# A change to a kernel

A Trainium2 kernel in raw Bass. Each change is traced through the code before it is run; then its result is given, and at the end why.

## The inputs

From the reference program:

~~~python
kernel_name = 'mk_dlrm_tower_d1_rec_r8_38ba11'
~~~

The reference program's inputs, by name, type and shape:

~~~text
r_dense_proj: float32 [2048, 128]
ids: int32 [2048, 26]
tbl_0: float32 [1250, 128]
tbl_1: float32 [125000, 128]
tbl_2: float32 [12500, 128]
tbl_3: float32 [12500, 128]
tbl_4: float32 [1000, 128]
tbl_5: float32 [12500, 128]
tbl_6: float32 [1250, 128]
tbl_7: float32 [1250, 128]
tbl_8: float32 [1000, 128]
tbl_9: float32 [1250, 128]
tbl_10: float32 [1000, 128]
tbl_11: float32 [12500, 128]
tbl_12: float32 [1000, 128]
tbl_13: float32 [1000, 128]
tbl_14: float32 [1250, 128]
tbl_15: float32 [12500, 128]
tbl_16: float32 [1250, 128]
tbl_17: float32 [12500, 128]
tbl_18: float32 [1250, 128]
tbl_19: float32 [1250, 128]
tbl_20: float32 [12500, 128]
tbl_21: float32 [1000, 128]
tbl_22: float32 [12500, 128]
tbl_23: float32 [1250, 128]
tbl_24: float32 [1250, 128]
tbl_25: float32 [1000, 128]
W_top1: float32 [607, 512]
b_top1: float32 [512]
W_top2: float32 [512, 256]
b_top2: float32 [256]
W_top3: float32 [256, 1]
~~~

## The kernel

This version passes the check below.

~~~python
import concourse.bass as bass
from concourse import mybir
from contextlib import ExitStack
import numpy as np
N_TABLES = 26
N_MATRIX = 8
def lookup_order(sizes):
    smallest = sorted(range(len(sizes)), key=lambda f: (sizes[f], f))[:N_MATRIX]
    return [f for f in range(len(sizes)) if f not in smallest] + smallest
def pair_rows(first_row, order):
    vector = [0] + [1 + f for f in order]
    n_vec = len(vector)
    rows, cols = np.triu_indices(n_vec, k=1)
    place = np.zeros((n_vec, n_vec), dtype=np.int64)
    place[rows, cols] = np.arange(len(rows))
    place[cols, rows] = np.arange(len(rows))
    return np.array([first_row + place[vector[n], vector[(n + k) % n_vec]]
                     for n in range(n_vec) for k in range(1, n_vec // 2 + 1)])
def dlrm_tower(nc, dense, ids_gather, ids_matrix, gather_tables, matrix_tables,
               w1_dense, w1_pairs, w1_again, b1, w2, b2, w3, y):
    fp32 = mybir.dt.float32
    fp32r = mybir.dt.float32r
    ALU = mybir.AluOpType
    ACT = mybir.ActivationFunctionType
    P = 128
    B, D = dense.shape
    NGT = len(gather_tables)
    NMT = len(matrix_tables)
    NT_ = 1 + NGT
    NV = NT_ + NMT
    PITCH = 32
    KD = NV // 2
    NC = 3
    KP = NV * KD // NC
    Q = 32
    NQ = P // Q
    U = 2
    UB = U * P
    TURNS = B // UB
    G4 = 4
    NG = -(-NT_ // G4)
    MG = -(-NMT // 2)
    KV = 125
    CV = [t.shape[0] // KV for t in matrix_tables]
    RING = 3
    EARLY = RING
    H1 = w1_dense.shape[1]
    H2 = w2.shape[1]
    C1, C2 = H1 // P, H2 // P
    assert all(t.shape[0] % KV == 0 for t in matrix_tables)
    groups = [list(range(g * G4, min(NT_, (g + 1) * G4))) for g in range(NG)]
    gathers = [len([v for v in g if v > 0]) for g in groups]
    ctx = ExitStack()
    with ctx:
        def sb(name, shape, dt=fp32):
            return ctx.enter_context(nc.sbuf_tensor(name, shape, dt))
        def pb(name, shape):
            return ctx.enter_context(nc.psum_tensor(name, shape, fp32))
        def sem(name):
            return ctx.enter_context(nc.semaphore(name))
        index = [sb(f"index{u}", [P, NGT], mybir.dt.int32) for u in range(U)]
        rows = [sb(f"rows{u}", [P, NT_ * D]) for u in range(U)]
        vecs = [sb(f"vecs{u}", [D, P, NV]) for u in range(U)]
        ids_early = sb("ids_early", [KV, EARLY, UB], mybir.dt.int32)
        ids_late = sb("ids_late", [KV, NMT - EARLY, UB], mybir.dt.int32)
        row_no = sb("row_no", [KV, 1], mybir.dt.int32)
        row_nof = sb("row_nof", [KV, 1])
        select = [sb(f"select{i}", [KV, max(CV[i::RING]), UB], fp32r) for i in range(RING)]
        staged = sb("staged", [P, 2 * max(CV) * D])
        RAW = max(CV) * D
        raw_at = [staged[0:KV, 0:RAW], staged[0:KV, RAW:2 * RAW],
                  rows[1][0:KV, D:D + CV[2] * D], rows[1][0:KV, D + CV[2] * D:D + (CV[2] + CV[3]) * D]]
        RAW_OF = [0, 1, 2, 3] + [m % 2 for m in range(4, NMT)]
        def table_raw(m):
            return raw_at[RAW_OF[m]][:, 0:CV[m] * D].rearrange("p (c d) -> p c d", d=D)
        table_hi = [sb(f"table_hi{m}", [KV, CV[m], D], fp32r) for m in range(NMT)]
        table_lo = [sb(f"table_lo{m}", [KV, CV[m], D], fp32r) for m in range(NMT)]
        GRAM = (NV + KD) * PITCH
        gram_b = sb("gram_b", [P, U * GRAM])
        assert C1 * UB + C2 * UB + U * NV * KD <= 2 * max(CV) * D
        h1_t = staged[:, 0:C1 * UB].rearrange("p (c b) -> p c b", b=UB)
        h2_t = staged[:, C1 * UB:(C1 + C2) * UB].rearrange("p (c b) -> p c b", b=UB)
        pairs_b = [staged[:, (C1 + C2) * UB + u * NV * KD:(C1 + C2) * UB + (u + 1) * NV * KD]
                   for u in range(U)]
        pairs_hi = sb("pairs_hi", [KP, NC, UB], fp32r)
        pairs_lo = sb("pairs_lo", [KP, NC, UB], fp32r)
        dense_hi = sb("dense_hi", [D, UB], fp32r)
        dense_lo = sb("dense_lo", [D, UB], fp32r)
        h1_hi = sb("h1_hi", [P, C1, UB], fp32r)
        h1_lo = sb("h1_lo", [P, C1, UB], fp32r)
        y_row = sb("y_row", [1, UB])
        ident = sb("ident", [P, P])
        w1d = sb("w1d", [D, H1])
        w1e = sb("w1e", [D, H1])
        assert NC * H1 + C1 * H2 <= U * GRAM
        w1p = gram_b[0:KP, 0:NC * H1].rearrange("p (c n) -> p c n", n=H1)
        w2s = gram_b[:, NC * H1:NC * H1 + C1 * H2].rearrange("p (c n) -> p c n", n=H2)
        w1s_hi = sb("w1s_hi", [D, H1], fp32r)
        w1s_lo = sb("w1s_lo", [D, H1], fp32r)
        w1p_hi = sb("w1p_hi", [KP, NC, H1], fp32r)
        w1p_lo = sb("w1p_lo", [KP, NC, H1], fp32r)
        w2_hi = sb("w2_hi", [P, C1, H2], fp32r)
        w2_lo = sb("w2_lo", [P, C1, H2], fp32r)
        w3s = sb("w3s", [P, C2])
        b1s = sb("b1s", [P, C1])
        b2s = sb("b2s", [P, C2])
        vec_ps = [pb(f"vec_ps{i}", [P, 512]) for i in range(3)]
        gram_ps = pb("gram_ps", [P, Q * PITCH])
        pair_ps = vec_ps[2]
        h1_ps = pb("h1_ps", [P, C1, UB])
        h2_ps = pb("h2_ps", [P, C2, UB])
        index_in = [sem(f"index_in{u}") for u in range(U)]
        dense_in = [sem(f"dense_in{u}") for u in range(U)]
        early_in = sem("early_in")
        late_in = sem("late_in")
        table_in = [sem(f"table_in{i}") for i in range(4)]
        gathered = [[sem(f"gathered{u}_{g}") for g in range(NG)] for u in range(U)]
        tiles_begun = sem("tiles_begun")
        weights_in = sem("weights_in")
        ident_zero = sem("ident_zero")
        ident_ready = sem("ident_ready")
        row_no_made = sem("row_no_made")
        row_no_ready = sem("row_no_ready")
        hi_ready = sem("hi_ready")
        lo_ready = sem("lo_ready")
        w1_summed = sem("w1_summed")
        weights_hi = sem("weights_hi")
        weights_lo = sem("weights_lo")
        ids_ahead = sem("ids_ahead")
        gram_cleared = sem("gram_cleared")
        selected = sem("selected")
        looked_up = sem("looked_up")
        looked_kept = sem("looked_kept")
        vec_made = sem("vec_made")
        kept_act = sem("kept_act")
        kept_dve = sem("kept_dve")
        gram_made = sem("gram_made")
        gram_kept = sem("gram_kept")
        pairs_picked = sem("pairs_picked")
        pairs_made = sem("pairs_made")
        pairs_high = sem("pairs_high")
        pairs_low = sem("pairs_low")
        dense_high = sem("dense_high")
        dense_low = sem("dense_low")
        h1_made = sem("h1_made")
        h1_kept = sem("h1_kept")
        h1_high = sem("h1_high")
        h1_low = sem("h1_low")
        h2_made = sem("h2_made")
        h2_kept = sem("h2_kept")
        y_made = sem("y_made")
        y_kept = sem("y_kept")
        y_out = sem("y_out")
        T_PER_TURN = U * NG
        LOOKED = [("M", g) for g in range(MG)]
        LOOKED_FIRST = LOOKED
        LOOKED_LATER = LOOKED[:2] + [("X", U - 1 - U)] + LOOKED[2:]
        T_FIRST = [("T", k) for k in range(NG)]
        T_SECOND = [("T", k) for k in range(NG, T_PER_TURN)]
        USUAL = LOOKED_LATER + T_FIRST + T_SECOND + [("X", 0)]
        IN_FIRST_TURN = LOOKED_FIRST + T_FIRST + T_SECOND + [("X", 0)]
        IN_LAST_TURN = LOOKED_LATER + T_FIRST + [("X", 0)] + T_SECOND + [("X", U - 1)]
        def bank_of(user):
            kind, n = user
            return {"M": n % 2, "T": n % 3, "X": 2}[kind]
        def by_act(k):
            return k % 2 == 0
        def groups_kept(engine_is_act, k):
            return len([i for i in range(k + 1) if by_act(i) == engine_is_act])
        PER_ACT = groups_kept(True, T_PER_TURN - 1)
        PER_DVE = groups_kept(False, T_PER_TURN - 1)
        def wait_emptied(pe, turn, user, turns_ago):
            kind, n = user
            if kind == "M":
                pe.wait_ge(looked_kept, turn * MG + (n + 1 - turns_ago * MG))
            elif kind == "X":
                pe.wait_ge(pairs_high, turn * U + (n + 1 - turns_ago * U))
                pe.wait_ge(pairs_low, turn * U + (n + 1 - turns_ago * U))
            elif by_act(n):
                pe.wait_ge(kept_act, turn * PER_ACT + (groups_kept(True, n) - turns_ago * PER_ACT))
            else:
                pe.wait_ge(kept_dve, turn * PER_DVE + (groups_kept(False, n) - turns_ago * PER_DVE))
        def wait_bank(pe, turn, user, first, last=False):
            users = IN_FIRST_TURN if first else IN_LAST_TURN if last else USUAL
            before = [x for x in users[:users.index(user)] if bank_of(x) == bank_of(user)]
            if before:
                wait_emptied(pe, turn, before[-1], 0)
            elif not first:
                wait_emptied(pe, turn, [x for x in USUAL if bank_of(x) == bank_of(user)][-1], 1)
        block = ctx.enter_context(nc.Block())
        ids_g = ids_gather.rearrange("(t p) f -> t p f", p=P)
        dense_rows = dense.rearrange("(t p) d -> t p d", p=P)
        y_rows = y.rearrange("(t b) o -> t o b", b=UB)
        ROUNDS = TURNS - 1 + U
        ALL = slice(0, UB)
        TILE = [slice(u * P, (u + 1) * P) for u in range(U)]
        ids_m = ids_matrix.rearrange("f (t b) -> t f b", b=UB)
        def on_all(turn, lo, hi):
            return ids_m[turn, lo:hi, :].rearrange("f (o b) -> o f b", o=1).broadcast_to([KV, hi - lo, UB])
        @block.sync
        def _(sp):
            for u in range(U):
                sp.dma_start(index[u][:, :], ids_g[u, :, :]).then_inc(index_in[u], 16)
            sp.dma_start(ids_early[:, :, :], on_all(0, 0, EARLY)).then_inc(early_in, 16)
            for m in range(NMT):
                if m >= 4:
                    sp.wait_ge(lo_ready, max(n for n in range(m) if RAW_OF[n] == RAW_OF[m]) + 1)
                sp.dma_start(table_raw(m),
                             matrix_tables[m].rearrange("(c k) d -> k c d", k=KV)).then_inc(table_in[RAW_OF[m]], 16)
                if m == 3:
                    sp.dma_start(ids_late[:, :, :], on_all(0, EARLY, NMT)).then_inc(late_in, 16)
                    for u in range(U):
                        sp.dma_start(rows[u][:, 0:D], dense_rows[u, :, :]).then_inc(dense_in[u], 16)
            with sp.Fori(1, TURNS) as i:
                sp.wait_ge(selected, (i - 1) * NMT + EARLY)
                sp.dma_start(ids_early[:, :, :], on_all(i, 0, EARLY)).then_inc(early_in, 16)
                sp.wait_ge(selected, i * NMT)
                sp.dma_start(ids_late[:, :, :], on_all(i, EARLY, NMT)).then_inc(late_in, 16)
                for u in range(U):
                    sp.wait_ge(vec_made, (i * U + (u - U + 1)) * NG)
                    sp.dma_start(index[u][:, :], ids_g[i * U + u, :, :]).then_inc(index_in[u], 16)
                    sp.dma_start(rows[u][:, 0:D], dense_rows[i * U + u, :, :]).then_inc(dense_in[u], 16)
        @block.gpsimd
        def _(pool):
            nc.gpsimd.iota(row_no[:, :], pattern=[[0, 1]], base=0, channel_multiplier=1).then_inc(row_no_made, 1)
            nc.gpsimd.memset(ident[:, :], 0.0).then_inc(ident_zero, 1)
            pool.wait_ge(ident_zero, 1)
            nc.gpsimd.affine_select(out=ident[:, :], in_=ident[:, :], compare_op=ALU.not_equal, fill=1.0, base=0,
                                    pattern=[[-1, P]], channel_multiplier=1).then_inc(ident_ready, 1)
            def gather_tile(turn, u, first):
                if not first:
                    pool.wait_ge(vec_made, (turn * U + (u - U + 1)) * NG)
                pool.wait_ge(index_in[u], (turn + 1) * 16)
                pool.sem_inc(tiles_begun, 1)
                for g in range(NG):
                    for v in groups[g]:
                        if v > 0:
                            nc.gpsimd.indirect_dma_start(
                                out=rows[u][:, v * D:(v + 1) * D], out_offset=None, in_=gather_tables[v - 1][:, :],
                                in_offset=bass.IndirectOffsetOnAxis(ap=index[u][:, v - 1:v], axis=0),
                            ).then_inc(gathered[u][g], 16)
            gather_tile(0, 0, True)
            pool.wait_ge(lo_ready, 4)
            gather_tile(0, 1, True)
            with pool.Fori(1, TURNS) as i:
                for u in range(U):
                    gather_tile(i, u, False)
        @block.tensor
        def _(pe):
            def look_up(turn, group, first):
                wait_bank(pe, turn, ("M", group), first)
                for m in range(2 * group, min(2 * group + 2, NMT)):
                    if first:
                        pe.wait_ge(hi_ready, m + 1)
                        pe.wait_ge(lo_ready, m + 1)
                    pe.wait_ge(selected, turn * NMT + (m + 1))
                    out = vec_ps[bank_of(("M", group))][:, (m % 2) * UB:(m % 2 + 1) * UB]
                    for c in range(CV[m]):
                        nc.tensor.matmul(out, table_hi[m][:, c, :], select[m % RING][:, c, :], start=c == 0, stop=False)
                        last = nc.tensor.matmul(out, table_lo[m][:, c, :], select[m % RING][:, c, :], start=False,
                                                stop=c == CV[m] - 1)
                    last.then_inc(looked_up, 1)
            def tile_vectors(turn, u, first, last_turn=False):
                for g in range(NG):
                    if g == 0:
                        pe.wait_ge(dense_in[u], (turn + 1) * 16)
                    pe.wait_ge(gathered[u][g], (turn + 1) * (16 * gathers[g]))
                    mine = ("T", u * NG + g)
                    wait_bank(pe, turn, mine, first, last_turn)
                    for k, v in enumerate(groups[g]):
                        last = nc.tensor.transpose(vec_ps[bank_of(mine)][:, k * P:(k + 1) * P],
                                                   rows[u][:, v * D:(v + 1) * D], ident[:, :])
                    last.then_inc(vec_made, 1)
            def tile_gram(turn, u, first):
                pe.wait_ge(kept_act, turn * PER_ACT + groups_kept(True, u * NG + NG - 1))
                pe.wait_ge(kept_dve, turn * PER_DVE + groups_kept(False, u * NG + NG - 1))
                pe.wait_ge(looked_kept, (turn + 1) * MG)
                if not (first and u == 0):
                    pe.wait_ge(gram_kept, turn * U + u)
                for j in range(Q):
                    for q in range(NQ):
                        mine = vecs[u][:, q * Q + j, :]
                        last = nc.tensor.matmul(gram_ps[q * Q:q * Q + NV, j * PITCH:j * PITCH + NV], mine, mine,
                                                start=True, stop=True)
                last.then_inc(gram_made, 1)
            def tile_pairs(turn, tile, first, last_turn=False):
                u = tile % U
                pe.wait_ge(pairs_picked, turn * U + (tile + 1))
                wait_bank(pe, turn, ("X", tile), first, last_turn)
                for c in range(NC):
                    last = nc.tensor.transpose(pair_ps[0:KP, c * P:(c + 1) * P], pairs_b[u][:, c * KP:(c + 1) * KP],
                                               ident[:, :])
                last.then_inc(pairs_made, 1)
            def products(out, w_hi, w_lo, x_hi, x_lo, start, stop):
                nc.tensor.matmul(out, w_hi, x_lo, start=start, stop=False)
                nc.tensor.matmul(out, w_lo, x_hi, start=False, stop=False)
                return nc.tensor.matmul(out, w_hi, x_hi, start=False, stop=stop)
            def layer1(rnd, cols, tiles, first):
                for part in (pairs_high, pairs_low, dense_high, dense_low):
                    pe.wait_ge(part, tiles)
                if not first:
                    pe.wait_ge(h1_kept, rnd * C1)
                for o in range(C1):
                    out, rows_o = h1_ps[:, o, cols], slice(o * P, (o + 1) * P)
                    products(out, w1s_hi[:, rows_o], w1s_lo[:, rows_o], dense_hi[:, cols], dense_lo[:, cols], True, False)
                    for c in range(NC):
                        last = products(out, w1p_hi[:, c, rows_o], w1p_lo[:, c, rows_o], pairs_hi[:, c, cols],
                                        pairs_lo[:, c, cols], False, c == NC - 1)
                    last.then_inc(h1_made, 1)
            def layer2(rnd, cols, first):
                if not first:
                    pe.wait_ge(y_kept, rnd)
                pe.wait_ge(h1_high, (rnd + 1) * (C1 // 2))
                pe.wait_ge(h1_low, (rnd + 1) * (C1 // 2))
                for o in range(C2):
                    rows_o = slice(o * P, (o + 1) * P)
                    for c in range(C1):
                        last = products(h2_ps[:, o, cols], w2_hi[:, c, rows_o], w2_lo[:, c, rows_o], h1_hi[:, c, cols],
                                        h1_lo[:, c, cols], c == 0, c == C1 - 1)
                    last.then_inc(h2_made, 1)
            def layer3(rnd, cols):
                pe.wait_ge(h2_kept, (rnd + 1) * C2)
                for c in range(C2):
                    last = nc.tensor.matmul(h2_ps[0:1, 0, cols], w3s[:, c:c + 1], h2_t[:, c, cols], start=c == 0,
                                            stop=c == C2 - 1)
                last.then_inc(y_made, 1)
            def turn_all(turn, before, first, second, last=False):
                for group in range(MG):
                    look_up(turn, group, first)
                    if group == 1 and not first:
                        tile_pairs(turn, -1, False)
                tile_vectors(turn, 0, first)
                if not first:
                    layer1(before, ALL, before * U + U, second)
                tile_gram(turn, 0, first)
                if not first:
                    layer2(before, ALL, second)
                if last:
                    tile_pairs(turn, 0, first, True)
                    layer3(before, ALL)
                    layer1(turn, TILE[0], turn * U + 1, False)
                    layer2(turn, TILE[0], False)
                    layer3(turn, TILE[0])
                    tile_vectors(turn, 1, first, True)
                else:
                    tile_vectors(turn, 1, first)
                    tile_pairs(turn, 0, first)
                    if not first:
                        layer3(before, ALL)
                tile_gram(turn, 1, first)
            pe.wait_ge(ident_ready, 1)
            pe.wait_ge(gram_cleared, 1)
            turn_all(0, None, True, False)
            pe.wait_ge(weights_hi, 3)
            pe.wait_ge(weights_lo, 3)
            turn_all(1, 0, False, True)
            with pe.Fori(2, TURNS - 1) as i:
                turn_all(i, i - 1, False, False)
            turn_all(TURNS - 1, TURNS - 2, False, False, last=True)
            tile_pairs(TURNS - 1, U - 1, False, True)
            layer1(ROUNDS - 1, TILE[1], TURNS * U, False)
            layer2(ROUNDS - 1, TILE[1], False)
            layer3(ROUNDS - 1, TILE[1])
        @block.scalar
        def _(act):
            def load_weights():
                act.dma_start(w1d[:, :], w1_dense[:, :]).then_inc(weights_in, 16)
                act.dma_start(w1e[:, :], w1_again[:, :]).then_inc(weights_in, 16)
                act.dma_start(w1p, w1_pairs.rearrange("(c k) n -> k c n", k=KP)).then_inc(weights_in, 16)
                act.dma_start(w2s, w2.rearrange("(c k) n -> k c n", k=P)).then_inc(weights_in, 16)
                with nc.allow_non_contiguous_dma(reason="small columns, once"):
                    act.dma_start(w3s[:, :], w3.rearrange("(c k) o -> k (c o)", k=P)).then_inc(weights_in, 16)
                    act.dma_start(b1s[:, :], b1.rearrange("(c k) -> k c", k=P)).then_inc(weights_in, 16)
                    act.dma_start(b2s[:, :], b2.rearrange("(c k) -> k c", k=P)).then_inc(weights_in, 16)
            def raise_table(m):
                act.wait_ge(table_in[RAW_OF[m]], RAW_OF[:m + 1].count(RAW_OF[m]) * 16)
                nc.scalar.copy(table_hi[m][:, :, :], table_raw(m)).then_inc(hi_ready, 1)
            def keep_looked_up(turn, group, first):
                n = min(2, NMT - 2 * group)
                act.wait_ge(looked_up, turn * NMT + (2 * group + n))
                if group == 0 and not first:
                    act.wait_ge(gram_made, turn * U)
                at = NT_ + 2 * group
                for u in range(U):
                    src = vec_ps[bank_of(("M", group))][:, 0:n * UB].rearrange("p (m u b) -> p u b m", u=U, b=P)
                    last = nc.scalar.copy(vecs[u][:, :, at:at + n], src[:, u])
                last.then_inc(looked_kept, 1)
            def keep_pairs(turn, u):
                act.wait_ge(pairs_made, turn * U + (u + 1))
                nc.scalar.copy(pairs_hi[:, :, TILE[u]],
                               pair_ps[0:KP, 0:NC * P].rearrange("p (c b) -> p c b", b=P)).then_inc(pairs_high, 1)
            def keep_vectors(turn, u):
                for g in range(NG):
                    k = u * NG + g
                    bank = vec_ps[bank_of(("T", k))]
                    if not by_act(k):
                        continue
                    act.wait_ge(vec_made, turn * (U * NG) + (u * NG + g + 1))
                    n = len(groups[g])
                    nc.scalar.copy(vecs[u][:, :, g * G4:g * G4 + n],
                                   bank[:, 0:n * P].rearrange("p (v b) -> p b v", b=P)).then_inc(kept_act, 1)
            def keep_dense(turn, u):
                act.wait_ge(kept_act, turn * PER_ACT + groups_kept(True, u * NG + NG - 1))
                act.wait_ge(kept_dve, turn * PER_DVE + groups_kept(False, u * NG + NG - 1))
                nc.scalar.copy(dense_hi[:, TILE[u]], vecs[u][:, :, 0]).then_inc(dense_high, 1)
            def relu1(rnd, cols, first):
                if not first:
                    act.wait_ge(h2_made, rnd * C2)
                for o in range(C1):
                    act.wait_ge(h1_made, rnd * C1 + (o // 2 * 2 + 2))
                    nc.scalar.activation(h1_t[:, o, cols], h1_ps[:, o, cols], ACT.Relu,
                                         bias=b1s[:, o:o + 1]).then_inc(h1_kept, 1)
                    if o % 2:
                        act.wait_ge(h1_kept, rnd * C1 + (o + 1))
                        nc.scalar.copy(h1_hi[:, o - 1:o + 1, cols], h1_t[:, o - 1:o + 1, cols]).then_inc(h1_high, 1)
            def relu2(rnd, cols, first):
                if not first:
                    act.wait_ge(y_made, rnd)
                act.wait_ge(h2_made, (rnd + 1) * C2)
                for o in range(C2):
                    nc.scalar.activation(h2_t[:, o, cols], h2_ps[:, o, cols], ACT.Relu,
                                         bias=b2s[:, o:o + 1]).then_inc(h2_kept, 1)
            def give_y(turn, rnd, cols, first):
                act.wait_ge(y_made, rnd + 1)
                if not first:
                    act.wait_ge(y_out, rnd * 16)
                nc.scalar.copy(y_row[:, cols], h2_ps[0:1, 0, cols]).then_inc(y_kept, 1)
                act.wait_ge(y_kept, rnd + 1)
                act.dma_start(y_rows[turn, :, cols], y_row[:, cols]).then_inc(y_out, 16)
            def turn_all(turn, before, first, second, last=False):
                for group in range(MG):
                    keep_looked_up(turn, group, first)
                    if first and group == 0:
                        for m in range(6, NMT):
                            raise_table(m)
                    if first and group == 1:
                        act.wait_ge(weights_in, 7 * 16)
                        nc.scalar.copy(w1p_hi[:, :, :], w1p).then_inc(weights_hi, 1)
                        nc.scalar.copy(w2_hi[:, :, :], w2s).then_inc(weights_hi, 1)
                    if group == 1 and not first:
                        keep_pairs(before, U - 1)
                if first:
                    act.wait_ge(w1_summed, 1)
                    nc.scalar.copy(w1s_hi[:, :], w1d[:, :]).then_inc(weights_hi, 1)
                keep_vectors(turn, 0)
                if not first:
                    relu1(before, ALL, second)
                keep_dense(turn, 0)
                if not first:
                    relu2(before, ALL, second)
                if last:
                    keep_pairs(turn, 0)
                    give_y(before, before, ALL, second)
                    relu1(turn, TILE[0], False)
                    relu2(turn, TILE[0], False)
                    give_y(turn, turn, TILE[0], False)
                    keep_vectors(turn, 1)
                    keep_dense(turn, 1)
                else:
                    keep_vectors(turn, 1)
                    keep_dense(turn, 1)
                    keep_pairs(turn, 0)
                    if not first:
                        give_y(before, before, ALL, second)
            for m in range(6):
                raise_table(m)
                if m == 3:
                    load_weights()
            turn_all(0, None, True, False)
            turn_all(1, 0, False, True)
            with act.Fori(2, TURNS - 1) as i:
                turn_all(i, i - 1, False, False)
            turn_all(TURNS - 1, TURNS - 2, False, False, last=True)
            keep_pairs(TURNS - 1, U - 1)
            relu1(ROUNDS - 1, TILE[1], False)
            relu2(ROUNDS - 1, TILE[1], False)
            give_y(TURNS - 1, ROUNDS - 1, TILE[1], False)
            act.wait_ge(y_out, ROUNDS * 16)
        @block.vector
        def _(dve):
            nc.vector.memset(gram_ps[:, :], 0.0).then_inc(gram_cleared, 1)
            dve.wait_ge(row_no_made, 1)
            nc.vector.tensor_copy(row_nof[:, :], row_no[:, :]).then_inc(row_no_ready, 1)
            def split_table(m):
                dve.wait_ge(hi_ready, m + 1)
                nc.vector.tensor_tensor(table_lo[m][:, :, :], table_raw(m),
                                        table_hi[m][:, :, :].bitcast(fp32), ALU.subtract).then_inc(lo_ready, 1)
            def make_ahead(turn, late):
                half = ids_late if late else ids_early
                dve.wait_ge(late_in if late else early_in, (turn + 1) * 16)
                nc.vector.tensor_scalar(half[:, :, :], half[:, :, :], row_nof[:, 0:1],
                                        None, ALU.subtract).then_inc(ids_ahead, 1)
            def make_selection(turn, m, first):
                if m in (0, EARLY):
                    late = int(m == EARLY)
                    make_ahead(turn, late)
                    dve.wait_ge(ids_ahead, turn * 2 + (late + 1))
                if m >= RING:
                    dve.wait_ge(looked_up, turn * NMT + (m - RING + 1))
                elif not first:
                    last_user = max(n for n in range(NMT) if n % RING == m % RING)
                    dve.wait_ge(looked_up, turn * NMT + (last_user + 1 - NMT))
                ids = ids_early[:, m, :] if m < EARLY else ids_late[:, m - EARLY, :]
                for c in range(CV[m]):
                    last = nc.vector.tensor_scalar(select[m % RING][:, c, :], ids, float(c * KV), None, ALU.is_equal)
                last.then_inc(selected, 1)
            def lower_pairs(turn, u):
                dve.wait_ge(pairs_high, turn * U + (u + 1))
                nc.vector.tensor_tensor(pairs_lo[:, :, TILE[u]], pair_ps[0:KP, 0:NC * P].rearrange("p (c b) -> p c b", b=P),
                                        pairs_hi[:, :, TILE[u]].bitcast(fp32), ALU.subtract).then_inc(pairs_low, 1)
            def lower_dense(turn, u):
                dve.wait_ge(dense_high, turn * U + (u + 1))
                nc.vector.tensor_tensor(dense_lo[:, TILE[u]], vecs[u][:, :, 0], dense_hi[:, TILE[u]].bitcast(fp32),
                                        ALU.subtract).then_inc(dense_low, 1)
            def lower_h1(rnd, cols):
                for bank in range(C1 // 2):
                    two = slice(2 * bank, 2 * bank + 2)
                    dve.wait_ge(h1_high, rnd * (C1 // 2) + (bank + 1))
                    nc.vector.tensor_tensor(h1_lo[:, two, cols], h1_t[:, two, cols], h1_hi[:, two, cols].bitcast(fp32),
                                            ALU.subtract).then_inc(h1_low, 1)
            def sum_weights():
                dve.wait_ge(weights_in, 7 * 16)
                nc.vector.tensor_tensor(w1d[:, :], w1d[:, :], w1e[:, :], ALU.add).then_inc(w1_summed, 1)
            def split_weights():
                for n, (lo, hi, w) in enumerate(((w1p_lo[:, :, :], w1p_hi[:, :, :], w1p), (w2_lo[:, :, :], w2_hi[:, :, :], w2s),
                                                 (w1s_lo[:, :], w1s_hi[:, :], w1d[:, :]))):
                    dve.wait_ge(weights_hi, n + 1)
                    nc.vector.tensor_tensor(lo, w, hi.bitcast(fp32), ALU.subtract).then_inc(weights_lo, 1)
            def keep_vectors(turn, u, first):
                for g in range(NG):
                    if by_act(u * NG + g):
                        continue
                    dve.wait_ge(vec_made, turn * (U * NG) + (u * NG + g + 1))
                    n = len(groups[g])
                    nc.vector.tensor_copy(vecs[u][:, :, g * G4:g * G4 + n],
                                          vec_ps[bank_of(("T", u * NG + g))][:, 0:n * P].rearrange("p (v b) -> p b v", b=P)
                                          ).then_inc(kept_dve, 1)
            def turn_products(turn, u, first):
                dve.wait_ge(gram_made, turn * U + (u + 1))
                if not first:
                    dve.wait_ge(pairs_made, turn * U + (u - U + 1))
                src = gram_ps[:, :].rearrange("p (j m) -> p m j", m=PITCH)
                nc.vector.transpose(gram_b[:, u * GRAM:u * GRAM + NV * PITCH], src[:, 0:NV, :])
                nc.vector.transpose(gram_b[:, u * GRAM + NV * PITCH:(u + 1) * GRAM], src[:, 0:KD, :]).then_inc(gram_kept, 1)
                dve.wait_ge(gram_kept, turn * U + (u + 1))
                picked = bass.AP(gram_b, u * GRAM + PITCH, [[U * GRAM, P], [PITCH + 1, NV], [PITCH, KD]])
                nc.vector.tensor_copy(pairs_b[u].rearrange("p (n k) -> p n k", k=KD),
                                      picked).then_inc(pairs_picked, 1)
            def turn_all(turn, before, first, second, last):
                for m in range(EARLY, NMT):
                    if first and m >= 4:
                        split_table(m)
                    if first and m == NMT - 1:
                        sum_weights()
                    make_selection(turn, m, first)
                if not first:
                    lower_pairs(before, U - 1)
                keep_vectors(turn, 0, first)
                if first:
                    split_weights()
                if not last:
                    for m in range(2):
                        make_selection(turn + 1, m, False)
                if not first:
                    lower_h1(before, ALL)
                lower_dense(turn, 0)
                if not last:
                    make_selection(turn + 1, EARLY - 1, False)
                turn_products(turn, 0, first)
                if last:
                    lower_pairs(turn, 0)
                    lower_h1(turn, TILE[0])
                    keep_vectors(turn, 1, first)
                    lower_dense(turn, 1)
                else:
                    keep_vectors(turn, 1, first)
                    lower_dense(turn, 1)
                    lower_pairs(turn, 0)
                turn_products(turn, 1, first)
            dve.wait_ge(row_no_ready, 1)
            make_selection(0, 0, True)
            split_table(0)
            split_table(1)
            make_selection(0, 1, True)
            split_table(2)
            make_selection(0, 2, True)
            split_table(3)
            turn_all(0, None, True, False, False)
            with dve.Fori(1, TURNS - 1) as i:
                turn_all(i, i - 1, False, False, False)
            turn_all(TURNS - 1, TURNS - 2, False, False, True)
            lower_pairs(TURNS - 1, U - 1)
            lower_h1(ROUNDS - 1, TILE[1])
def kernel(r_dense_proj, ids, W_top1, b_top1, W_top2, b_top2, W_top3, **tables):
    import concourse.bacc as bacc
    from concourse.bass_utils import run_bass_kernel_spmd
    nc = bacc.Bacc("TRN2", target_bir_lowering=False, num_devices=1, dynamic_dma_scratch_size=8192)
    arrays = {}
    def given(name, a):
        a = np.ascontiguousarray(a)
        arrays[name] = a
        return nc.dram_tensor(name, a.shape, mybir.dt.from_np(a.dtype), kind="ExternalInput").ap()
    D = r_dense_proj.shape[1]
    W = np.asarray(W_top1)
    ids = np.asarray(ids)
    order = lookup_order([tables[f"tbl_{f}"].shape[0] for f in range(N_TABLES)])
    gather, matrix = order[:-N_MATRIX], order[-N_MATRIX:]
    args = [
        given("dense", r_dense_proj), given("ids_gather", ids[:, gather]), given("ids_matrix", ids[:, matrix].T),
        [given(f"tbl_{f}", tables[f"tbl_{f}"]) for f in gather],
        [given(f"tbl_{f}", tables[f"tbl_{f}"]) for f in matrix],
        given("w1_dense", W[0:D]), given("w1_pairs", W[pair_rows(D, order)]), given("w1_again", W[W.shape[0] - D:]),
        given("b1", b_top1), given("w2", W_top2), given("b2", b_top2), given("w3", W_top3),
    ]
    y = nc.dram_tensor("y", (r_dense_proj.shape[0], W_top3.shape[1]), mybir.dt.float32, kind="ExternalOutput").ap()
    dlrm_tower(nc, *args, y)
    r = run_bass_kernel_spmd(nc, [arrays], core_ids=[0])
    return r.results[0]["y"]
~~~

## The check

Each version is built for the chip and then run in the instruction-level simulator with its race detector on. The run must end, and the outputs must be finite and agree with the reference within bounds. A version can fail by a data race, a semaphore race, a deadlock, NaN or inf, wrong values, a read of memory that it has not written, or a refusal by the build. The simulator fills memory that was never written with NaN and refuses most reads of bytes that still belong to an earlier tile.

## Change 1, to the kernel above

~~~diff
--- before.py
+++ after.py
@@ -159,7 +159,7 @@
         T_SECOND = [("T", k) for k in range(NG, T_PER_TURN)]
         USUAL = LOOKED_LATER + T_FIRST + T_SECOND + [("X", 0)]
         IN_FIRST_TURN = LOOKED_FIRST + T_FIRST + T_SECOND + [("X", 0)]
-        IN_LAST_TURN = LOOKED_LATER + T_FIRST + [("X", 0)] + T_SECOND + [("X", U - 1)]
+        IN_LAST_TURN = USUAL + [("X", U - 1)]
         def bank_of(user):
             kind, n = user
             return {"M": n % 2, "T": n % 3, "X": 2}[kind]
@@ -191,8 +191,6 @@
         ids_g = ids_gather.rearrange("(t p) f -> t p f", p=P)
         dense_rows = dense.rearrange("(t p) d -> t p d", p=P)
         y_rows = y.rearrange("(t b) o -> t o b", b=UB)
-        ROUNDS = TURNS - 1 + U
-        ALL = slice(0, UB)
         TILE = [slice(u * P, (u + 1) * P) for u in range(U)]
         ids_m = ids_matrix.rearrange("f (t b) -> t f b", b=UB)
         def on_all(turn, lo, hi):
@@ -260,13 +258,13 @@
                         last = nc.tensor.matmul(out, table_lo[m][:, c, :], select[m % RING][:, c, :], start=False,
                                                 stop=c == CV[m] - 1)
                     last.then_inc(looked_up, 1)
-            def tile_vectors(turn, u, first, last_turn=False):
+            def tile_vectors(turn, u, first):
                 for g in range(NG):
                     if g == 0:
                         pe.wait_ge(dense_in[u], (turn + 1) * 16)
                     pe.wait_ge(gathered[u][g], (turn + 1) * (16 * gathers[g]))
                     mine = ("T", u * NG + g)
-                    wait_bank(pe, turn, mine, first, last_turn)
+                    wait_bank(pe, turn, mine, first)
                     for k, v in enumerate(groups[g]):
                         last = nc.tensor.transpose(vec_ps[bank_of(mine)][:, k * P:(k + 1) * P],
                                                    rows[u][:, v * D:(v + 1) * D], ident[:, :])
@@ -295,58 +293,50 @@
                 nc.tensor.matmul(out, w_hi, x_lo, start=start, stop=False)
                 nc.tensor.matmul(out, w_lo, x_hi, start=False, stop=False)
                 return nc.tensor.matmul(out, w_hi, x_hi, start=False, stop=stop)
-            def layer1(rnd, cols, tiles, first):
+            def layer1(turn, first):
                 for part in (pairs_high, pairs_low, dense_high, dense_low):
-                    pe.wait_ge(part, tiles)
-                if not first:
-                    pe.wait_ge(h1_kept, rnd * C1)
+                    pe.wait_ge(part, (turn + 1) * U)
+                if not first:
+                    pe.wait_ge(h1_kept, turn * C1)
                 for o in range(C1):
-                    out, rows_o = h1_ps[:, o, cols], slice(o * P, (o + 1) * P)
-                    products(out, w1s_hi[:, rows_o], w1s_lo[:, rows_o], dense_hi[:, cols], dense_lo[:, cols], True, False)
+                    out, rows_o = h1_ps[:, o, :], slice(o * P, (o + 1) * P)
+                    products(out, w1s_hi[:, rows_o], w1s_lo[:, rows_o], dense_hi[:, :], dense_lo[:, :], True, False)
                     for c in range(NC):
-                        last = products(out, w1p_hi[:, c, rows_o], w1p_lo[:, c, rows_o], pairs_hi[:, c, cols],
-                                        pairs_lo[:, c, cols], False, c == NC - 1)
+                        last = products(out, w1p_hi[:, c, rows_o], w1p_lo[:, c, rows_o], pairs_hi[:, c, :],
+                                        pairs_lo[:, c, :], False, c == NC - 1)
                     last.then_inc(h1_made, 1)
-            def layer2(rnd, cols, first):
-                if not first:
-                    pe.wait_ge(y_kept, rnd)
-                pe.wait_ge(h1_high, (rnd + 1) * (C1 // 2))
-                pe.wait_ge(h1_low, (rnd + 1) * (C1 // 2))
+            def layer2(turn, first):
+                if not first:
+                    pe.wait_ge(y_kept, turn)
+                pe.wait_ge(h1_high, (turn + 1) * (C1 // 2))
+                pe.wait_ge(h1_low, (turn + 1) * (C1 // 2))
                 for o in range(C2):
                     rows_o = slice(o * P, (o + 1) * P)
                     for c in range(C1):
-                        last = products(h2_ps[:, o, cols], w2_hi[:, c, rows_o], w2_lo[:, c, rows_o], h1_hi[:, c, cols],
-                                        h1_lo[:, c, cols], c == 0, c == C1 - 1)
+                        last = products(h2_ps[:, o, :], w2_hi[:, c, rows_o], w2_lo[:, c, rows_o], h1_hi[:, c, :],
+                                        h1_lo[:, c, :], c == 0, c == C1 - 1)
                     last.then_inc(h2_made, 1)
-            def layer3(rnd, cols):
-                pe.wait_ge(h2_kept, (rnd + 1) * C2)
+            def layer3(turn):
+                pe.wait_ge(h2_kept, (turn + 1) * C2)
                 for c in range(C2):
-                    last = nc.tensor.matmul(h2_ps[0:1, 0, cols], w3s[:, c:c + 1], h2_t[:, c, cols], start=c == 0,
+                    last = nc.tensor.matmul(h2_ps[0:1, 0, :], w3s[:, c:c + 1], h2_t[:, c, :], start=c == 0,
                                             stop=c == C2 - 1)
                 last.then_inc(y_made, 1)
-            def turn_all(turn, before, first, second, last=False):
+            def turn_all(turn, before, first, second):
                 for group in range(MG):
                     look_up(turn, group, first)
                     if group == 1 and not first:
                         tile_pairs(turn, -1, False)
                 tile_vectors(turn, 0, first)
                 if not first:
-                    layer1(before, ALL, before * U + U, second)
+                    layer1(before, second)
                 tile_gram(turn, 0, first)
                 if not first:
-                    layer2(before, ALL, second)
-                if last:
-                    tile_pairs(turn, 0, first, True)
-                    layer3(before, ALL)
-                    layer1(turn, TILE[0], turn * U + 1, False)
-                    layer2(turn, TILE[0], False)
-                    layer3(turn, TILE[0])
-                    tile_vectors(turn, 1, first, True)
-                else:
-                    tile_vectors(turn, 1, first)
-                    tile_pairs(turn, 0, first)
-                    if not first:
-                        layer3(before, ALL)
+                    layer2(before, second)
+                tile_vectors(turn, 1, first)
+                tile_pairs(turn, 0, first)
+                if not first:
+                    layer3(before)
                 tile_gram(turn, 1, first)
             pe.wait_ge(ident_ready, 1)
             pe.wait_ge(gram_cleared, 1)
@@ -354,13 +344,12 @@
             pe.wait_ge(weights_hi, 3)
             pe.wait_ge(weights_lo, 3)
             turn_all(1, 0, False, True)
-            with pe.Fori(2, TURNS - 1) as i:
+            with pe.Fori(2, TURNS) as i:
                 turn_all(i, i - 1, False, False)
-            turn_all(TURNS - 1, TURNS - 2, False, False, last=True)
             tile_pairs(TURNS - 1, U - 1, False, True)
-            layer1(ROUNDS - 1, TILE[1], TURNS * U, False)
-            layer2(ROUNDS - 1, TILE[1], False)
-            layer3(ROUNDS - 1, TILE[1])
+            layer1(TURNS - 1, False)
+            layer2(TURNS - 1, False)
+            layer3(TURNS - 1)
         @block.scalar
         def _(act):
             def load_weights():
@@ -403,31 +392,31 @@
                 act.wait_ge(kept_act, turn * PER_ACT + groups_kept(True, u * NG + NG - 1))
                 act.wait_ge(kept_dve, turn * PER_DVE + groups_kept(False, u * NG + NG - 1))
                 nc.scalar.copy(dense_hi[:, TILE[u]], vecs[u][:, :, 0]).then_inc(dense_high, 1)
-            def relu1(rnd, cols, first):
-                if not first:
-                    act.wait_ge(h2_made, rnd * C2)
+            def relu1(turn, first):
+                if not first:
+                    act.wait_ge(h2_made, turn * C2)
                 for o in range(C1):
-                    act.wait_ge(h1_made, rnd * C1 + (o // 2 * 2 + 2))
-                    nc.scalar.activation(h1_t[:, o, cols], h1_ps[:, o, cols], ACT.Relu,
+                    act.wait_ge(h1_made, turn * C1 + (o // 2 * 2 + 2))
+                    nc.scalar.activation(h1_t[:, o, :], h1_ps[:, o, :], ACT.Relu,
                                          bias=b1s[:, o:o + 1]).then_inc(h1_kept, 1)
                     if o % 2:
-                        act.wait_ge(h1_kept, rnd * C1 + (o + 1))
-                        nc.scalar.copy(h1_hi[:, o - 1:o + 1, cols], h1_t[:, o - 1:o + 1, cols]).then_inc(h1_high, 1)
-            def relu2(rnd, cols, first):
-                if not first:
-                    act.wait_ge(y_made, rnd)
-                act.wait_ge(h2_made, (rnd + 1) * C2)
+                        act.wait_ge(h1_kept, turn * C1 + (o + 1))
+                        nc.scalar.copy(h1_hi[:, o - 1:o + 1, :], h1_t[:, o - 1:o + 1, :]).then_inc(h1_high, 1)
+            def relu2(turn, first):
+                if not first:
+                    act.wait_ge(y_made, turn)
+                act.wait_ge(h2_made, (turn + 1) * C2)
                 for o in range(C2):
-                    nc.scalar.activation(h2_t[:, o, cols], h2_ps[:, o, cols], ACT.Relu,
+                    nc.scalar.activation(h2_t[:, o, :], h2_ps[:, o, :], ACT.Relu,
                                          bias=b2s[:, o:o + 1]).then_inc(h2_kept, 1)
-            def give_y(turn, rnd, cols, first):
-                act.wait_ge(y_made, rnd + 1)
-                if not first:
-                    act.wait_ge(y_out, rnd * 16)
-                nc.scalar.copy(y_row[:, cols], h2_ps[0:1, 0, cols]).then_inc(y_kept, 1)
-                act.wait_ge(y_kept, rnd + 1)
-                act.dma_start(y_rows[turn, :, cols], y_row[:, cols]).then_inc(y_out, 16)
-            def turn_all(turn, before, first, second, last=False):
+            def give_y(turn, first):
+                act.wait_ge(y_made, turn + 1)
+                if not first:
+                    act.wait_ge(y_out, turn * 16)
+                nc.scalar.copy(y_row[:, :], h2_ps[0:1, 0, :]).then_inc(y_kept, 1)
+                act.wait_ge(y_kept, turn + 1)
+                act.dma_start(y_rows[turn, :, :], y_row[:, :]).then_inc(y_out, 16)
+            def turn_all(turn, before, first, second):
                 for group in range(MG):
                     keep_looked_up(turn, group, first)
                     if first and group == 0:
@@ -444,38 +433,28 @@
                     nc.scalar.copy(w1s_hi[:, :], w1d[:, :]).then_inc(weights_hi, 1)
                 keep_vectors(turn, 0)
                 if not first:
-                    relu1(before, ALL, second)
+                    relu1(before, second)
                 keep_dense(turn, 0)
                 if not first:
-                    relu2(before, ALL, second)
-                if last:
-                    keep_pairs(turn, 0)
-                    give_y(before, before, ALL, second)
-                    relu1(turn, TILE[0], False)
-                    relu2(turn, TILE[0], False)
-                    give_y(turn, turn, TILE[0], False)
-                    keep_vectors(turn, 1)
-                    keep_dense(turn, 1)
-                else:
-                    keep_vectors(turn, 1)
-                    keep_dense(turn, 1)
-                    keep_pairs(turn, 0)
-                    if not first:
-                        give_y(before, before, ALL, second)
+                    relu2(before, second)
+                keep_vectors(turn, 1)
+                keep_dense(turn, 1)
+                keep_pairs(turn, 0)
+                if not first:
+                    give_y(before, second)
             for m in range(6):
                 raise_table(m)
                 if m == 3:
                     load_weights()
             turn_all(0, None, True, False)
             turn_all(1, 0, False, True)
-            with act.Fori(2, TURNS - 1) as i:
+            with act.Fori(2, TURNS) as i:
                 turn_all(i, i - 1, False, False)
-            turn_all(TURNS - 1, TURNS - 2, False, False, last=True)
             keep_pairs(TURNS - 1, U - 1)
-            relu1(ROUNDS - 1, TILE[1], False)
-            relu2(ROUNDS - 1, TILE[1], False)
-            give_y(TURNS - 1, ROUNDS - 1, TILE[1], False)
-            act.wait_ge(y_out, ROUNDS * 16)
+            relu1(TURNS - 1, False)
+            relu2(TURNS - 1, False)
+            give_y(TURNS - 1, False)
+            act.wait_ge(y_out, TURNS * 16)
         @block.vector
         def _(dve):
             nc.vector.memset(gram_ps[:, :], 0.0).then_inc(gram_cleared, 1)
@@ -512,11 +491,11 @@
                 dve.wait_ge(dense_high, turn * U + (u + 1))
                 nc.vector.tensor_tensor(dense_lo[:, TILE[u]], vecs[u][:, :, 0], dense_hi[:, TILE[u]].bitcast(fp32),
                                         ALU.subtract).then_inc(dense_low, 1)
-            def lower_h1(rnd, cols):
+            def lower_h1(turn):
                 for bank in range(C1 // 2):
                     two = slice(2 * bank, 2 * bank + 2)
-                    dve.wait_ge(h1_high, rnd * (C1 // 2) + (bank + 1))
-                    nc.vector.tensor_tensor(h1_lo[:, two, cols], h1_t[:, two, cols], h1_hi[:, two, cols].bitcast(fp32),
+                    dve.wait_ge(h1_high, turn * (C1 // 2) + (bank + 1))
+                    nc.vector.tensor_tensor(h1_lo[:, two, :], h1_t[:, two, :], h1_hi[:, two, :].bitcast(fp32),
                                             ALU.subtract).then_inc(h1_low, 1)
             def sum_weights():
                 dve.wait_ge(weights_in, 7 * 16)
@@ -546,7 +525,7 @@
                 picked = bass.AP(gram_b, u * GRAM + PITCH, [[U * GRAM, P], [PITCH + 1, NV], [PITCH, KD]])
                 nc.vector.tensor_copy(pairs_b[u].rearrange("p (n k) -> p n k", k=KD),
                                       picked).then_inc(pairs_picked, 1)
-            def turn_all(turn, before, first, second, last):
+            def turn_all(turn, before, first, last):
                 for m in range(EARLY, NMT):
                     if first and m >= 4:
                         split_table(m)
@@ -558,21 +537,23 @@
                 keep_vectors(turn, 0, first)
                 if first:
                     split_weights()
-                if not last:
-                    for m in range(2):
+                    dve.wait_ge(weights_lo, 3)
+                    turn_products(turn, 0, first)
+                    lower_dense(turn, 0)
+                    keep_vectors(turn, 1, first)
+                    for m in range(EARLY):
                         make_selection(turn + 1, m, False)
-                if not first:
-                    lower_h1(before, ALL)
-                lower_dense(turn, 0)
-                if not last:
-                    make_selection(turn + 1, EARLY - 1, False)
-                turn_products(turn, 0, first)
-                if last:
+                    lower_dense(turn, 1)
                     lower_pairs(turn, 0)
-                    lower_h1(turn, TILE[0])
-                    keep_vectors(turn, 1, first)
-                    lower_dense(turn, 1)
                 else:
+                    if not last:
+                        for m in range(2):
+                            make_selection(turn + 1, m, False)
+                    lower_h1(before)
+                    lower_dense(turn, 0)
+                    if not last:
+                        make_selection(turn + 1, EARLY - 1, False)
+                    turn_products(turn, 0, first)
                     keep_vectors(turn, 1, first)
                     lower_dense(turn, 1)
                     lower_pairs(turn, 0)
@@ -585,12 +566,12 @@
             split_table(2)
             make_selection(0, 2, True)
             split_table(3)
-            turn_all(0, None, True, False, False)
+            turn_all(0, None, True, False)
             with dve.Fori(1, TURNS - 1) as i:
-                turn_all(i, i - 1, False, False, False)
-            turn_all(TURNS - 1, TURNS - 2, False, False, True)
+                turn_all(i, i - 1, False, False)
+            turn_all(TURNS - 1, TURNS - 2, False, True)
             lower_pairs(TURNS - 1, U - 1)
-            lower_h1(ROUNDS - 1, TILE[1])
+            lower_h1(TURNS - 1)
 def kernel(r_dense_proj, ids, W_top1, b_top1, W_top2, b_top2, W_top3, **tables):
     import concourse.bacc as bacc
     from concourse.bass_utils import run_bass_kernel_spmd
~~~

### Trace

1. The diff, in order.
 - `IN_LAST_TURN` becomes `USUAL + [("X", U - 1)]`. It is the bank order of `vec_ps` for the last turn.
 - `ROUNDS` and `ALL` are removed.
 - PE: `tile_vectors` loses `last_turn`. `layer1`, `layer2` and `layer3` take `turn` and use all 256 columns of `h1_ps`, `h2_ps`, `dense_*`, `pairs_*`, `h1_*`. The special last turn goes, and the loop becomes `Fori(2, TURNS)`.
 - ACT: `relu1`, `relu2`, `give_y` likewise (`h1_t`, `h2_t`, `y_row`). The special last turn goes. The final wait is `TURNS * 16`.
 - DVE: `lower_h1(turn)` takes all columns. `turn_all` loses `second`. In turn 0 there is a new order: wait `weights_lo`, products of tile 0, `lower_dense` 0, `keep_vectors` 1, three selections for turn 1, `lower_dense` 1, `lower_pairs` 0, products of tile 1.

2. Names and arity. Is a removed name still read? The new `layer*`, `relu*`, `give_y` and `lower_h1` use `:` where `cols` stood, and `turn` for `rnd`. Sync and Pool use `TURNS`, `UB`, `P`. DVE calls `turn_all(0, None, True, False)`, `turn_all(i, i - 1, False, False)` and `turn_all(TURNS - 1, TURNS - 2, False, True)` against `(turn, before, first, last)`. PE and ACT calls have four arguments against four. Nothing dangles.

3. Bank order. NT_ = 19, NG = 5, MG = 4, and ten T groups per turn. USUAL is M0 M1 X-1 M2 M3 T0..T9 X0. Bank 2 has X-1, T2, T5, T8, X0. PE now issues this order on the last turn too: look-ups with `tile_pairs(turn, -1, False)` after group 1, T0..T4, T5..T9, `tile_pairs(turn, 0, first)`. Then comes `tile_pairs(TURNS - 1, U - 1, False, True)`, which finds X0 before ("X",1) and waits `pairs_high` and `pairs_low` at `turn*2 + 1`. That is exactly tile 0 of the last turn emptied by both readers. The list and the issue order agree.

4. Turn 0 on DVE: does the new wait close? `split_weights()` increments `weights_lo` three times and `dve.wait_ge(weights_lo, 3)` follows. Its three waits on `weights_hi` need ACT's two copies after group 1 and `w1s_hi` after `w1_summed`. `sum_weights` precedes all of it on DVE. `keep_vectors(0,0)` comes first on DVE, but needs only `vec_made`. ACT's weight copies do not depend on any later DVE work. It closes.

5. `gram_b` holds `w1p` and `w2s`. Now the transposes of `turn_products(0,0)` come straight after the split, and the second half of the weights even lies across region u = 1. Could a transpose overwrite weights still being read? ACT's reads are completed by `weights_hi` 1 and 2, and DVE's own reads by `weights_lo` 3. The new wait puts the completion of every reader before the first transpose, so the removed distance between them costs nothing.

6. `turn_products(0,0)` waits `gram_made >= 1`. PE's `tile_gram(0,0)` needs `kept_act` 3 (k = 0, 2, 4), `kept_dve` 2 (k = 1, 3) and `looked_kept` 4. ACT reaches k = 0, 2, 4 after `w1s_hi`; DVE has done `keep_vectors(0,0)`. No selection of turn 1 is needed by any of them, so delaying those is harmless here. `pairs_b[0]` lies in `staged`, once `table_raw`; its raw readers are finished, since every `split_table` is earlier on DVE after `hi_ready`, and `looked_kept` 4 implies PE saw `lo_ready` 8.

7. Next `lower_dense(0,0)` waits `dense_high` 1, from ACT's `keep_dense(0,0)`, which needs the same five kept groups. Then `keep_vectors(0,1)` takes k = 5, 7, 9. PE at T8 (bank 2) waits for T5's `kept_dve` 3, given by this loop; T6 waits T3, T7 waits T4 (ACT), T9 waits T6 (ACT). DVE and ACT both proceed in the order of k, so no circle. `tile_pairs(0,0)` needs `pairs_picked` 1 (already made) and T8 emptied by ACT. `tile_gram(0,1)` needs `gram_kept >= 1`, also made.

8. Selections for turn 1, moved later. `make_ahead(1, 0)` waits `early_in` 32. Sync's first trip issues that load after `selected >= 3`, true before turn 0's body. Selections 0, 1, 2 wait `looked_up` 7, 8, 6, all reached before `tile_gram(0,0)`. Then turn 1 continues with m = 3, which waits `looked_up >= 9`; PE gets there with `selected` 9. Sync's `selected >= 8` for `ids_late` is turn 0's own count, and `vec_made` 5 and 10 come from PE independently. The order cannot stall.

9. Tail of turn 0: `lower_dense(0,1)` waits `dense_high` 2, `lower_pairs(0,0)` waits `pairs_high` 1. ACT does `keep_vectors(0,1)`, `keep_dense(0,1)`, `keep_pairs(0,0)` with needs met in step 7. `turn_products(0,1)` waits `gram_made` 2. All close. `vecs[1][:,:,0]` is written by DVE itself (k = 5), then read by DVE: is that read-after-write fenced? The Trainium skill's VectorE page says queue order alone does not make it safe. Here `dense_high` 2 follows ACT's wait on `kept_dve`, so the write has completed.

10. Does moving `lower_dense(0,0)` behind the products endanger `vecs[0][:,:,0]`? ACT overwrites it at turn 1's T0, after `vec_made` 11. PE reached that after `tile_pairs(1,-1)`, which waits `pairs_picked` 2, incremented by DVE after both `lower_dense`. The Trainium skill calls DVE's queue strict FIFO. Ordered.

11. Middle turn, i = 3: the DVE `else` branch is selections 0, 1, `lower_h1(2)`, `lower_dense(3,0)`, selection 2, products 0, vectors 1, dense 1, pairs 0, products 1. It is the old middle order. `relu1(2)` waits `h2_made >= 2*C2`, i.e. rounds 0 and 1; `layer1(2)` waits 6 on four semaphores, the old `before*U + U`.

12. Last turn L = TURNS-1, now ordinary. `layer3(L-1)` follows `tile_pairs(L,0)`; `give_y(L-1)` follows `keep_pairs(L,0)`. DVE reaches `lower_pairs(L,0)` after `lower_dense(L,1)`, with no selection to make. Tail: `layer1(L)` waits TURNS*2 on the four parts (ACT and DVE each end with tile 1's pairs) and `h1_kept >= L*C1` from rounds 0..L-1. `layer2(L)` waits `y_kept >= L`. `relu2(L)` waits `y_made >= L`, `give_y(L)` waits `y_made` TURNS and `y_out` L*16. TURNS output DMAs give TURNS*16. Counts agree, and no wait expects an extra round.

13. Overwrites across rounds. `dense_hi` tile 0 of L is written after `relu1(L-1)` has seen every `h1_made`, so `layer1(L-1)` has finished reading; `pairs_hi` tile 0 comes later still. `h1_t` is rewritten after `h2_made`, which required `h1_low`. `h2_t` is rewritten after `y_made`. The former half-column rounds shared nothing that is still needed.

14. Banks and operand shapes. `h1_ps[:, o, :]` is 256 fp32 = 1 KiB, two outputs per bank. The second output's start clears the bank's bits only once the first group is finished, and `relu1` waits for both. `y_row[:, :]` is [1, 256] into `y_rows[turn, :, :]` of [1, 256]. These match the former `ALL` slices. No new space.

15. Weighing: the riskiest new access is the early transpose into `gram_b` over the staged weights, closed by `dve.wait_ge(weights_lo, 3)` together with the `weights_hi` waits. The reordered first turn has no cycle, and the plain last turn has matching counts. The forecast is that the version passes.

Verdict before the run: it passes the check (chance of passing: 93 in 100).

### Result

The version passed the check.

## Why change 1 passed

A near version failed with a data race:

~~~text
RaceCondition: Single-core race (core 0)
WRITE(gram_b) without proper synchronization with prior op READ(gram_b) which is DVE instruction #82, but this WRITE is only synchronized with DVE instructions through #81.
Prior Instruction I-2513 : DVE TensorTensor wait:S[weights_hi]>=1 out=[dt.float32r@w1p_lo_set:[[1536, 117], [1, 1536]]] in=[dt.float32@gram_b_set:[[2560, 117], [1, 1536]], dt.float32@w1p_hi_set:[[1536, 117], [1, 1536]]] op=AluOpType.subtract  update:S[weights_lo]++1
Current Instruction I-2519 : DVE StreamTranspose wait:S[gram_made]>=1 out=[dt.float32@gram_b_set:[[2560, 128], [1, 864]]] in=[dt.float32@gram_ps_set:[[1024, 128], [1, 27], [32, 32]]] 
~~~

From that version to this one:

~~~diff
--- before.py
+++ after.py
@@ -538,4 +538,5 @@
                 if first:
                     split_weights()
+                    dve.wait_ge(weights_lo, 3)
                     turn_products(turn, 0, first)
                     lower_dense(turn, 0)
~~~

The easiest place to break is turn 0 on DVE. `gram_b` first holds the staged weights `w1p` and `w2s`, and is then the destination of the transposes in `turn_products(0, 0)`. The change puts those transposes directly after `split_weights()`, whose first subtract reads the same bytes.

Before the change, `make_selection(turn + 1, 0, False)` stood between them. Its wait on `ids_ahead` for a later DVE instruction covered the subtracts. With the selections moved later, only `dve.wait_ge(weights_lo, 3)` does so. ACT's own reads are covered by the `weights_hi` waits.

The near version lacks that wait. Its message names the pair: the TensorTensor that writes `w1p_lo` and reads 1536 columns of `gram_b`, and the StreamTranspose that writes 864 columns. `gram_made` covers DVE only "through #81", the subtract being #82. That fits the code: `gram_made` follows PE's wait on `kept_dve` 2, and those copies precede the subtracts.

The deciding rule is that DVE issue order does not order a write after an earlier read; a wait or an explicit drain must. The message shows this for the checker. The Trainium skill measures same-engine read-after-write only, so it leaves open what this pair does on a chip.

The plain last turn keeps matching counts, ending at `TURNS * 16`.

The trace in hindsight. The forecast was right. Step 5 decided it: it named the `gram_b` overlap and closed it with `dve.wait_ge(weights_lo, 3)`, the line whose absence failed the near version. It did not name what guarded the old order, the `ids_ahead` wait in the selections. Recounted: `looked_up` 7, 8, 6 in step 8, `kept_dve` 3 at T8, and `vec_made` 11 with `pairs_picked` 2 in step 10 all agree with the code. The pass settles, for the simulator, the doubts over the reordered first turn and the ordinary last turn. No step rested on left-out lines.

To carry over. When instructions are moved out from between a read of a reused buffer and the overwrite of it on the same engine, check whether a wait inside the moved code was what ordered the two, and that another wait that covers the read, or an explicit drain, replaces it.
